# A change to a kernel

A Trainium2 kernel in raw Bass. Each change is traced through the code before it is run; then its result is given, and at the end why.

## The inputs

From the reference program:

~~~python
kernel_name = 'mk_flamingo_gated_d2_seqx_r4_c89df9'
~~~

The reference program's inputs, by name, type and shape:

~~~text
x: float32 [8, 112, 512]
ctx_512: float32 [8, 375, 128]
g_xattn: float32 [2]
g_ffn: float32 [2]
L0_xattn_Wq: float32 [2048, 512]
L0_xattn_w_kc_q: float32 [16, 128, 384]
L0_xattn_w_kc_kv: float32 [16, 128, 128]
L0_xattn_W_qr: float32 [16, 384, 64]
L0_xattn_W_kr: float32 [16, 128, 64]
L0_xattn_Wo: float32 [512, 2048]
L0_ffn_w1: float32 [2048, 512]
L0_ffn_b1: float32 [2048]
L0_ffn_w2: float32 [512, 2048]
L0_ffn_b2: float32 [512]
L1_xattn_Wq: float32 [2048, 512]
L1_xattn_w_kc_q: float32 [16, 128, 384]
L1_xattn_w_kc_kv: float32 [16, 128, 128]
L1_xattn_W_qr: float32 [16, 384, 64]
L1_xattn_W_kr: float32 [16, 128, 64]
L1_xattn_Wo: float32 [512, 2048]
L1_ffn_W0: float32 [2048, 512]
L1_ffn_bias0: float32 [2048]
L1_ffn_W1: float32 [512, 2048]
L1_ffn_bias1: float32 [512]
~~~

## The kernel

This version passes the check below. Parts that the changes do not touch are left out, as marked.

~~~python
from contextlib import ExitStack
import concourse.bass as bass
from concourse import mybir
ALU = mybir.AluOpType
ACT = mybir.ActivationFunctionType
AX_X = mybir.AxisListType.X
F32 = mybir.dt.float32
F16 = mybir.dt.float16
BF16 = mybir.dt.bfloat16
ds = bass.ds
P = 128
B, S, D = 8, 112, 512
L, DC = 375, 128
# ... lines 14 to 18 left out
LC, LP = 3, L // 3
# ... lines 20 to 27 left out
W_SCALE = 64.0
M_SCALE = 1024.0
P_SCALE = 2.0 ** 14
KV_SCALE = 64.0
# ... lines 32 to 108 left out
def flamingo(nc, x_d, out_d, w, tab):
    with ExitStack() as ctx:
# ... lines 111 to 130 left out
        rinv = sb("rinv", [P, 2, 2], F32)
        SCRATCH = 17152
        arena = sb("arena", [P, 22528], F32)
        scratch = sb("scratch", [P, SCRATCH], F32)
# ... lines 135 to 195 left out
        ps = ctx.enter_context(nc.psum_tensor("ps", [P, 8, 512], F32))
# ... lines 197 to 253 left out
        def norm_apply(dve, m, t, x):
# ... lines 255 to 257 left out
            nc.vector.tensor_scalar(xn_sb[:, t % 2, :], x[:, t, :], n_mv[:, t, 0:1],
                                    n_rstd[:, t:t + 1], ALU.subtract,
                                    ALU.mult).then_inc(m.normed, 1)
# ... lines 261 to 268 left out
        def norm_high(act, m, t, bank):
            act.wait_ge(m.turned, t + 1)
            nc.scalar.activation(xnT[:, 0, :, t * P:(t + 1) * P],
                                 ps[:, bank, :].rearrange("p (c n) -> p c n", c=DK),
                                 ACT.Copy).then_inc(m.high, 1)
        def norm_low(dve, m, t, bank):
            dve.wait_ge(m.high, t + 1)
            nc.vector.tensor_tensor(xnT[:, 1, :, t * P:(t + 1) * P],
                                    ps[:, bank, :].rearrange("p (c n) -> p c n", c=DK),
                                    xnT[:, 0, :, t * P:(t + 1) * P],
                                    ALU.subtract).then_inc(m.low, 1)
# ... lines 280 to 288 left out
        KV_ROWS = ((0, 112), (112, LP))
# ... lines 290 to 307 left out
        def start_gpsimd(pool):
# ... lines 309 to 314 left out
            for c in range(LC):
                nc.gpsimd.tensor_tensor(kvn[0:LP, :, c, :], kvraw[0:LP, :, c, :],
                                        ropek[0:LP, 0, c:c + 1, :].to_broadcast([LP, B, DC]),
                                        ALU.mult)
                for lo, hi in ((0, DC // 2), (DC // 2, 0)):
                    last = nc.gpsimd.tensor_tensor(
                        kvt[0:LP, :, c, lo:lo + DC // 2], kvraw[0:LP, :, c, hi:hi + DC // 2],
                        ropek[0:LP, 1, c:c + 1, lo:lo + DC // 2].to_broadcast([LP, B, DC // 2]),
                        ALU.mult)
            last.then_inc(kv_chain, 1)
            pool.wait_ge(kv_chain, 1)
            for b in range(0, B, 2):
                nc.gpsimd.tensor_tensor(kvn[0:LP, b:b + 2], kvn[0:LP, b:b + 2],
                                        kvt[0:LP, b:b + 2], ALU.add).then_inc(kv_roped, 1)
        def start_vector(dve):
# ... lines 330 to 340 left out
            nc.vector.tensor_scalar(gscaled[:, :], gates[:, 0:2], 1.0 / W_SCALE, None, ALU.mult)
# ... lines 342 to 348 left out
        def kv_turn(pe, b):
# ... lines 350 to 353 left out
            for c in range(LC):
                last = nc.tensor.transpose(ps[:, 6 + b % 2, c * LP:(c + 1) * LP],
                                           kvn[0:LP, b, c, :], ident[0:LP, 0:LP])
            last.then_inc(kv_turned, 1)
        def kv_halves(act, b):
            act.wait_ge(kv_turned, b + 1)
            nc.scalar.activation(kvT[:, 0, b * L:(b + 1) * L], ps[:, 6 + b % 2, 0:L],
                                 ACT.Copy).then_inc(kv_high, 1)
        def kvn_high(act, b):
            act.wait_ge(kv_roped, b // 2 + 1)
            nc.scalar.activation(kvn_hi[0:LP, b:b + 2], kvn[0:LP, b:b + 2], ACT.Copy,
                                 scale=KV_SCALE).then_inc(kvn_halved, 1)
        def kvn_low(dve, b):
            dve.wait_ge(kvn_halved, b // 2 + 1)
            nc.vector.scalar_tensor_tensor(
                kvn_lo[0:LP, b:b + 2].rearrange("p b c d -> p (b c d)"),
                kvn[0:LP, b:b + 2].rearrange("p b c d -> p (b c d)"), KV_SCALE,
                kvn_hi[0:LP, b:b + 2].rearrange("p b c d -> p (b c d)"),
                ALU.mult, ALU.subtract).then_inc(kvn_split, 1)
        def kv_lows(dve, b):
            dve.wait_ge(kv_high, b + 1)
            nc.vector.tensor_tensor(kvT[:, 1, b * L:(b + 1) * L], ps[:, 6 + b % 2, 0:L],
                                    kvT[:, 0, b * L:(b + 1) * L],
                                    ALU.subtract).then_inc(kv_low, 1)
# ... lines 378 to 380 left out
        def attention(layer):
# ... lines 382 to 414 left out
            turn_high = sem(f"{tag}_transposed_high")
            turn_out = sem(f"{tag}_transposed_out")
# ... lines 417 to 462 left out
            turn_ps = ps[:, 6:8, :].rearrange("p a b -> p (a b)")[:, 0:LC * 288]\
# ... lines 464 to 478 left out
            with nc.Block() as block:
# ... lines 480 to 496 left out
                def _(pe):
                    def scores(p, s):
# ... lines 499 to 504 left out
                        for i, (a, b) in enumerate(((qr_hi, kr_hi), (qr_hi, kr_lo), (qr_lo, kr_hi))):
                            for hh in range(2):
                                rows = slice(hh * R, (hh + 1) * R)
                                last = nc.tensor.matmul(scores_ps[:, hh, 0:L], a[rows, s, :],
# ... lines 509 to 522 left out
                    def turn(p, s):
                        pe.wait_ge(prob_done, nth(p, B, s))
                        pe.wait_ge(turn_out, nth(p, B, s))
                        for c in range(LC):
                            for hh in range(2):
                                last = nc.tensor.transpose(
                                    turn_ps[0:LP, c, hh * S:(hh + 1) * S],
                                    prob[0:S, s % 2, hh, c * LP:(c + 1) * LP], ident[0:S, 0:S])
                        last.then_inc(turn_done, 1)
                    def weigh(it, slot):
                        p, s = batch(it, slot, 3)
                        pe.wait_ge(turn_out, nth(p, B, s) + 1)
# ... lines 535 to 537 left out
                        for c in range(LC):
                            cols = slice(c * 2 * S, (c + 1) * 2 * S)
                            for i, (kv, pr) in enumerate(((kvn_hi, probT_hi), (kvn_hi, probT_lo),
                                                          (kvn_lo, probT_hi))):
                                last = nc.tensor.matmul(bank(it, ("S", slot))[:, 0:2 * S],
                                                        kv[0:LP, s, c, :],
                                                        pr[0:LP, s % 2, cols],
# ... lines 545 to 557 left out
                    def group(p, g):
# ... lines 559 to 565 left out
                        q, hh = pair_of(p, g), n % 2
# ... lines 567 to 571 left out
                        if kind == "A":
                            pe.wait_ge(split_lo, nth(q, 2, 0))
                            cols = slice((n // 2) * HALF, (n // 2 + 1) * HALF)
                            last = three(out[:, 0:HALF],
                                         [lambda c, v=v: v[:, c, hh * K:(hh + 1) * K]
# ... lines 577 to 588 left out
                        if kind == "B":
# ... lines 590 to 592 left out
                            last = three(out[:, 0:HALF],
                                         [lambda c, v=v: v[:, hh, j * P:(j + 1) * P]
# ... lines 595 to 603 left out
                                    last = nc.tensor.matmul(out[cols, 0:HALF], wqr[:, c, cols],
                                                            roped[:, h, c, :],
                                                            start=(c == 0), stop=(c == QK - 1))
                        if kind == "G":
                            pe.wait_ge(raw["qr"], nth(q, 1, 0) * 32)
                            for c in range(QK):
                                last = nc.tensor.transpose(out[:, c * P:(c + 1) * P],
                                                           raw_qr[:, c * P:(c + 1) * P], eye)
                        if kind == "R":
                            pe.wait_ge(raw["qr"], nth(q, 1, 0) * 32)
                            last = nc.tensor.transpose(out[:, 0:2 * R], raw_qr[:, DCQ:DCQ + DC],
                                                       eye)
                        if kind == "U":
                            pe.wait_ge(raw["kckv"], nth(q, 1, 0) * 16)
                            pe.wait_ge(raw["wo"], nth(q, 1, 0) * 16)
                            last = nc.tensor.matmul(out, raw_kckv[:, hh, :], raw_wo[:, hh, :],
                                                    start=True, stop=True)
                        if kind == "W":
                            pe.wait_ge(raw["kcq"], nth(q, 1, 0) * 16)
                            pe.wait_ge(group_out, nth_group(q, ("G", 0)))
                            for h in range(2):
                                cols = slice(h * R, (h + 1) * R)
                                for c in range(QK):
                                    at_k = (h * QK + c) * K
                                    last = nc.tensor.matmul(out[:, cols],
                                                            raw_kcq[:, at_k:at_k + K],
                                                            wqr[:, c, cols],
                                                            start=(c == 0), stop=(c == QK - 1))
                        if kind == "M":
                            pe.wait_ge(raw["wq"], nth(q, 1, 0) * 16)
                            pe.wait_ge(group_out, nth_group(q, ("W", 0)))
                            for c in range(DK):
                                for h in range(2):
                                    at_q = h * D + c * P
                                    last = nc.tensor.matmul(
                                        out[:, (2 * c + h) * R:(2 * c + h + 1) * R],
                                        raw_wq[:, at_q:at_q + P], w_sb[:, h * R:(h + 1) * R],
                                        start=True, stop=True)
                        last.then_inc(group_done, 1)
                    def iteration(p, slots=range(B)):
                        for s in slots:
                            for g in TENSOR[layer][s]:
                                if g[0] == "X":
                                    if is_batch(p):
                                        scores(p, s)
                                elif g[0] == "T":
                                    if is_batch(batch(p, s, 2)[0]):
                                        turn(*batch(p, s, 2))
                                elif g[0] not in MARKS and runs(p, g):
                                    group(p, g)
                            if layer == 0 and first(p):
                                for b in kv_behind.get(s, ()):
                                    kv_turn(pe, b)
                    if layer == 0:
                        start_tensor(pe)
                    pe.sem_inc(group_done, N_THIS)
                    pe.sem_inc(turn_done, 2)
                    pe.sem_inc(sum_done, 2)
                    iteration(-1)
                    pe.wait_ge(group_out, NG)
                    if layer == 0:
                        pe.wait_ge(kv_low, B)
                    iteration(0)
                    with pe.Fori(1, PAIRS - 1) as p:
                        iteration(p)
                    iteration(PAIRS - 1)
                    iteration(PAIRS, range(3))
                @block.scalar
                def _(act):
                    def exps(p, s):
                        act.wait_ge(max_done, nth(p, B, s))
                        act.wait_ge(turn_done, nth(p, B, s))
                        for hh in range(2):
                            last = nc.scalar.activation(
                                prob[0:S, s % 2, hh, :], scores_ps[0:S, hh, 0:L], ACT.Exp,
                                bias=mxn[0:S, s % 2, hh:hh + 1],
                                accum_out=rsum[0:S, s % 2, hh:hh + 1])
                        last.then_inc(exp_done, 1)
                    def turned_out(p, s):
                        act.wait_ge(turn_done, nth(p, B, s) + 2)
                        act.wait_ge(sum_done, nth(p, B, s))
                        nc.scalar.activation(
                            probT_hi[0:LP, s % 2, :].rearrange("p (c n) -> p c n", c=LC),
                            turn_ps[0:LP, :, 0:2 * S], ACT.Copy,
                            scale=P_SCALE).then_inc(turn_high, 1)
                    def sums_high(p, s, slot):
                        act.wait_ge(sum_done, nth(p, B, s) + 2)
                        nc.scalar.activation(ctx_hi[:, ds(2 * p, 2), s * S:(s + 1) * S],
                                             sums_ps(slot), ACT.Copy,
                                             scale=1.0 / (P_SCALE * KV_SCALE)).then_inc(sum_high, 1)
                    def keys_out(p, g):
                        q, b = pair_of(p, g), g[1]
                        act.wait_ge(k_done, nth(q, B, b))
                        if not (first(p) or (isinstance(q, int) and q == 0 and b < 2)):
                            act.wait_ge(k_ready, nth(q, B, b - 2))
                        nc.scalar.activation(kr[:, b % 2, 0:L], bank(p, g)[:, 0:L], ACT.Copy,
                                             scale=1.0 / W_SCALE).then_inc(k_out, 1)
                    def group_hi(p, g):
                        if g[0] == "S":
                            sums_high(*batch(p, g[1], 3), g[1])
                        if g[0] == "K":
                            keys_out(p, g)
                        if g[0] not in SPLIT_KINDS:
                            return
                        q = pair_of(p, g)
                        act.wait_ge(group_done, nth_group(q, g))
                        if g[0] == "U":
                            nc.scalar.activation(u_hi[:, ds(2 * q + g[1], 1), :],
                                                 bank(p, g)[:, None, :], ACT.Copy,
                                                 scale=W_SCALE).then_inc(group_high, 1)
                        else:
                            src, hi, _, scale = pieces(p, g)
                            nc.scalar.activation(hi, src, ACT.Copy, scale=scale)\
                                .then_inc(group_high, 1)
                    def weights_high(q, n):
                        name = ("wq", "kcq")[n]
                        act.wait_ge(raw[name], nth(q, 1, 0) * 16)
                        if not (isinstance(q, int) and q == 0):
                            act.wait_ge(group_done, nth_group(q - 1, (("A", 3), ("B", 3, 3))[n]))
                        if n == 0:
                            dst, src = wq_hi.rearrange("p c n -> p (c n)"), raw_wq
                        else:
                            dst, src = kcq_hi.rearrange("p c n -> p (c n)"), raw_kcq
                        nc.scalar.activation(dst, src, ACT.Copy,
                                             scale=W_SCALE).then_inc(split_hi, 1)
                    def iteration(p, slots=range(B)):
                        for s in slots:
                            for g in SCALAR[layer][s]:
                                if g[0] == "T":
                                    if is_batch(batch(p, s, 2)[0]):
                                        turned_out(*batch(p, s, 2))
                                elif g[0] == "E":
                                    if is_batch(p):
                                        exps(p, s)
                                elif g[0] == "H":
                                    if is_batch(p + 1):
                                        weights_high(p + 1, g[1])
                                elif g[0] == "V":
                                    if is_batch(p):
                                        absolute(p, g[1])
                                elif g[0] not in MARKS and runs(p, g):
                                    group_hi(p, g)
                            if layer == 0 and first(p):
                                for b in kv_behind.get(s, ()):
                                    kv_halves(act, b)
                                    if b % 2:
                                        kvn_high(act, b - 1)
                    def load_abs(p, i):
                        act.dma_start(wabs[:, i % 2:i % 2 + 1, :],
                                      w["w12"][ds(p, 1), :, i * ABS_W:(i + 1) * ABS_W]
                                      .rearrange("a p n -> p a n")).then_inc(abs_loaded[i % 2], 16)
                    def absolute(p, i):
                        if not (isinstance(p, int) and p == PAIRS - 1 and i == 3):
                            if not (isinstance(p, int) and p == 0 and i == 0):
                                act.wait_ge(w_absed, 4 * p + i)
                            load_abs(*((p, i + 1) if i < 3 else (p + 1, 0)))
                        act.wait_ge(abs_loaded[i % 2], 32 * p + 16 * (i // 2) + 16)
                        nc.scalar.activation(wabs[:, i % 2, :], wabs[:, i % 2, :], ACT.Abs,
                                             accum_out=asum[:, ds(4 * p + i, 1)])\
                            .then_inc(w_absed, 1)
                    if layer == 0:
                        start_scalar(act)
                        load_abs(0, 0)
                    else:
                        act.preload_act_table(ACT.Exp)
                    act.sem_inc(exp_done, 1)
                    act.sem_inc(group_high, sum(g in split_order for g in this))
                    iteration(-1)
                    iteration(0)
                    with act.Fori(1, PAIRS - 1) as p:
                        iteration(p)
                    iteration(PAIRS - 1)
                    iteration(PAIRS, range(3))
                @block.vector
                def _(dve):
                    def maxima(p, s):
                        dve.wait_ge(scores_done, nth(p, B, s))
                        nc.vector.tensor_reduce(mxn[0:S, s % 2, :], scores_ps[0:S, :, 0:L],
                                                AX_X, ALU.max, negate=True).then_inc(max_done, 1)
                    def reciprocals(p, s):
                        dve.wait_ge(exp_done, nth(p, B, s) + 1)
                        nc.vector.reciprocal(rinv[0:S, s % 2, :],
                                             rsum[0:S, s % 2, :]).then_inc(recip_done, 1)
                        if layer == 0:
                            return
                        dve.wait_ge(recip_done, nth(p, B, s))
                        for hh in range(2):
                            last = nc.vector.tensor_scalar(
                                prob[0:S, s % 2, hh, :], prob[0:S, s % 2, hh, :],
                                rinv[0:S, s % 2, hh:hh + 1], None, ALU.mult)
                        last.then_inc(prob_done, 1)
                    def sums_low(p, s, slot):
                        dve.wait_ge(sum_high, nth(p, B, s))
                        nc.vector.scalar_tensor_tensor(
                            ctx_lo[:, ds(2 * p, 2), s * S:(s + 1) * S], sums_ps(slot),
                            1.0 / (P_SCALE * KV_SCALE),
                            ctx_hi[:, ds(2 * p, 2), s * S:(s + 1) * S],
                            ALU.mult, ALU.subtract).then_inc(sum_out, 1)
                    def rope(p, q, g):
                        _, u, j = g
                        src = bank(p, g)[:, 0:HALF].rearrange("p (b n) -> p b n", b=B // 2)
                        for dst, t in (((roped[:, u % 2, 0], 0), (turned[:, 1], 4)),
                                       ((roped[:, u % 2, 1], 1), (turned[:, 0], 3)),
                                       ((roped[:, u % 2, 2], 2),),
                                       ((turned[:, 2], 5),))[j]:
                            last = nc.vector.tensor_tensor(
                                dst.rearrange("p (b n) -> p b n", b=B // 2), src,
                                ropeq[:, t:t + 1, :].to_broadcast([P, B // 2, S]), ALU.mult)
                        return last
                    def group_lo(p, g):
                        kind, n = g[0], g[1]
                        if kind == "S":
                            sums_low(*batch(p, n, 3), n)
                            return
                        if kind == "K":
                            return
                        q = pair_of(p, g)
                        if kind in SPLIT_KINDS:
                            dve.wait_ge(group_high, nth_split(q, g))
                            if kind == "U":
                                h = ds(2 * q + n, 1)
                                nc.vector.scalar_tensor_tensor(
                                    u_lo[:, h, :], bank(p, g)[:, None, :], W_SCALE, u_hi[:, h, :],
                                    ALU.mult, ALU.subtract).then_inc(group_out, 1)
                            else:
                                src, hi, lo, scale = pieces(p, g)
                                nc.vector.scalar_tensor_tensor(
                                    lo, src, scale, hi, ALU.mult,
                                    ALU.subtract).then_inc(group_out, 1)
                            return
                        dve.wait_ge(group_done, nth_group(q, g))
                        if kind == "G":
                            nc.vector.tensor_copy(wqr.rearrange("p c n -> p (c n)"),
                                                  bank(p, g)[:, 0:DCQ]).then_inc(group_out, 1)
                        if kind == "W":
                            nc.vector.tensor_copy(w_sb, bank(p, g)[:, 0:2 * R])\
                                .then_inc(group_out, 1)
                        if kind == "B":
                            if g[2] in (0, 3) and not (first(p) and n == 0):
                                dve.wait_ge(rope_add, nth(q, 8, 2 * (n - 1) + g[2] // 3))
                            rope(p, q, g).then_inc(group_out, 1)
                    def turned_low(p, s):
                        dve.wait_ge(turn_high, nth(p, B, s))
                        nc.vector.scalar_tensor_tensor(
                            probT_lo[0:LP, s % 2, :].rearrange("p (c n) -> p c n", c=LC),
                            turn_ps[0:LP, :, 0:2 * S], P_SCALE,
                            probT_hi[0:LP, s % 2, :].rearrange("p (c n) -> p c n", c=LC),
                            ALU.mult, ALU.subtract).then_inc(turn_out, 1)
                    def weights_low(q, n):
                        dve.wait_ge(split_hi, nth(q, 2, n))
                        hi, lo, src = ((wq_hi, wq_lo, raw_wq), (kcq_hi, kcq_lo, raw_kcq))[n]
                        nc.vector.scalar_tensor_tensor(
                            lo.rearrange("p c n -> p (c n)"), src, W_SCALE,
                            hi.rearrange("p c n -> p (c n)"), ALU.mult,
                            ALU.subtract).then_inc(split_lo, 1)
                    def iteration(p, slots=range(B)):
                        for s in slots:
                            for g in VECTOR[layer][s]:
                                if g[0] == "X":
                                    if is_batch(p):
                                        maxima(p, s)
                                elif g[0] == "T":
                                    if is_batch(batch(p, s, 2)[0]):
                                        turned_low(*batch(p, s, 2))
                                    if layer == 0 and isinstance(p, int) and p == 0 and s < B // 2:
                                        kvn_low(dve, 2 * s)
                                elif g[0] == "N":
                                    if is_batch(p):
                                        reciprocals(p, s)
                                elif g[0] == "L":
                                    if is_batch(p + 1):
                                        weights_low(p + 1, g[1])
                                elif g[0] not in MARKS and runs(p, g):
                                    group_lo(p, g)
                            if layer == 0 and first(p):
                                for b in kv_behind.get(s, ()):
                                    kv_lows(dve, b)
                    if layer == 0:
                        start_vector(dve)
                    dve.sem_inc(turn_out, 1)
                    dve.sem_inc(group_out, N_THIS)
                    iteration(-1)
                    iteration(0)
                    with dve.Fori(1, PAIRS - 1) as p:
                        iteration(p)
                    iteration(PAIRS - 1)
                    iteration(PAIRS, range(3))
                @block.gpsimd
                def _(pool):
                    def add(q, u, second):
                        pool.wait_ge(group_out, nth_group(q, ("B", u, 3 if second else 1)))
                        rows = slice(2, 3) if second else slice(0, 2)
                        nc.gpsimd.tensor_tensor(roped[:, u % 2, rows], roped[:, u % 2, rows],
                                                turned[:, rows], ALU.add).then_inc(rope_add, 1)
                    def keys_split(q, b):
                        pool.wait_ge(k_out, nth(q, B, b))
                        pool.sem_inc(taken, 1)
                        nc.gpsimd.tensor_copy(kr_hi[:, b % 2, 0:L], kr[:, b % 2, 0:L])\
                            .then_inc(k_high, 1)
                        pool.wait_ge(k_high, nth(q, B, b))
                        nc.gpsimd.tensor_tensor(kr_lo[:, b % 2, 0:L], kr[:, b % 2, 0:L],
                                                kr_hi[:, b % 2, 0:L],
                                                ALU.subtract).then_inc(k_ready, 1)
                    def normalise(p, s):
                        pool.wait_ge(recip_done, nth(p, B, s))
                        pool.sem_inc(taken, 1)
# ... lines 910 to 916 stand in the diff
                            for g in GPSIMD[layer][s]:
                                if g[0] == "N":
                                    if is_batch(p):
                                        normalise(p, s)
                                elif g[0] == "B" and runs(p, g):
                                    add(pair_of(p, g), g[1], g[2] == 3)
                                elif g[0] == "K" and runs(p, g):
                                    keys_split(pair_of(p, g), g[1])
                    if layer == 0:
                        start_gpsimd(pool)
                        pool.wait_ge(n0.turned, NT)
                    nc.gpsimd.memset(qr_hi[:, :, S:P], 0.0)
                    nc.gpsimd.memset(qr_lo[:, :, S:P], 0.0).then_inc(padded, 1)
                    iteration(-1)
                    iteration(0)
                    with pool.Fori(1, PAIRS - 1) as p:
                        iteration(p)
                    iteration(PAIRS - 1)
        f0_small = stat[:, 160:216].rearrange("p (a b) -> p a b", b=8)
        v1, r1, v2, r2, gs, m1, fac = [f0_small[:, i, 0:NT] for i in range(7)]
        nws = stat[:, 94:96]
        xq_early = xn_sb[:, :, :].rearrange("p a b -> p (a b)").bitcast(BF16)\
            .rearrange("p (t d) -> p t d", d=D)
        N_EARLY = 4
        f0_var = sem("f0_variances")
        f0_rstd1 = sem("f0_rstd1")
        f0_rstd2 = sem("f0_rstd2")
        xq_done = sem("f0_xq")
        def f0_rstd(pool, i, lo, hi):
            pool.wait_ge(f0_var, 2 * i + 1)
            nc.gpsimd.tensor_tensor(r1[:, lo:hi], v1[:, lo:hi], half_neg[:, lo:hi],
                                    ALU.pow).then_inc(f0_rstd1, 1)
            pool.wait_ge(f0_var, 2 * i + 2)
            nc.gpsimd.tensor_tensor(r2[:, lo:hi], v2[:, lo:hi], half_neg[:, lo:hi],
                                    ALU.pow).then_inc(f0_rstd2, 1)
        def f0_scales(dve, link, i, lo, hi):
            a, b, c, d, g, m_, f = [v[:, lo:hi] for v in (v1, r1, v2, r2, gs, m1, fac)]
            nc.vector.tensor_scalar(a, f0_mv[:, lo:hi, 1], EPS, None, ALU.add).then_inc(f0_var, 1)
            link(nc.vector.tensor_scalar(nws, wscale, -1.0 / 127.0, None, ALU.mult))
            dve.wait_ge(f0_rstd1, i + 1)
            link(nc.vector.tensor_tensor(c, b, b, ALU.mult))
            link(nc.vector.tensor_tensor(c, c, f0_mv[:, lo:hi, 1], ALU.mult))
            nc.vector.tensor_scalar(c, c, EPS, None, ALU.add).then_inc(f0_var, 1)
            dve.wait_ge(f0_rstd2, i + 1)
            link(nc.vector.tensor_tensor(d, b, d, ALU.mult))
            link(nc.vector.tensor_tensor(m_, f0_amax[:, lo:hi], d, ALU.mult))
            link(nc.vector.tensor_scalar(m_, m_, EPS, None, ALU.max))
            link(nc.vector.reciprocal(g, m_))
            link(nc.vector.scalar_tensor_tensor(g, g, 127.0, d, ALU.mult, ALU.mult))
            nc.vector.tensor_scalar(f, m_, nws[:, 0:1], None, ALU.mult)
        def f0_quantise(link, t, xq):
            link(nc.vector.tensor_scalar(xc[:, t, :], xc[:, t, :], gs[:, t:t + 1], MAGIC, ALU.mult,
                                         ALU.add))
            nc.vector.tensor_scalar(xq, xc[:, t, :], MAGIC, 127.0, ALU.subtract,
                                    ALU.min).then_inc(xq_done, 1)
        f0_mv = stat[:, 112:112 + 2 * NT].rearrange("p (t k) -> p t k", k=2)
        f0_amax = stat[:, 128:128 + NT]
        wscale = stat[:, 106:108]
        def out_projection(layer, x_from):
            tag = f"o{layer}"
            x_in = sem(f"{tag}_x_in")
            done = sem(f"{tag}_projected")
            added = sem(f"{tag}_added")
            wload = [sem(f"{tag}_w_loaded{i}") for i in range(2)]
            wused = sem(f"{tag}_w_used")
            high = sem(f"{tag}_w_high")
            summed = sem(f"{tag}_summed")
            total = sem(f"{tag}_total")
            chain = sem(f"{tag}_chain")
            m = Norm(f"n{layer + 1}o") if layer == 1 else None
            asum2 = stat[:, 104:106]
            thr = stat[:, 108:110]
            nthr = stat[:, 110:112]
            with nc.Block() as block:
                @block.sync
                def _(sp):
                    sp.dma_start(x_sb, x_from).then_inc(x_in, 16)
                    if layer == 0:
                        for n in range(2 * WC):
                            if n >= 2:
# ... lines 997 to 1041 left out
                def _(dve):
# ... lines 1043 to 1047 left out
                    def add(t):
# ... lines 1049 to 1051 left out
                        nc.vector.scalar_tensor_tensor(x_sb[:, t, :], ps[:, t % 2, :],
                                                       gscaled[:, layer:layer + 1], x_sb[:, t, :],
                                                       ALU.mult, ALU.add).then_inc(added, 1)
# ... lines 1055 to 1060 left out
                        link(nc.vector.tensor_scalar(xc[:, t, :], x_sb[:, t, :], f0_mv[:, t, 0:1],
                                                     None, ALU.subtract))
                        link(nc.vector.tensor_reduce(f0_amax[:, t:t + 1], xc[:, t, :], AX_X,
                                                     ALU.max, apply_absolute_value=True))
                    def ternary(n):
# ... lines 1066 to 1072 left out
                        nc.vector.scalar_tensor_tensor(wtern[g][:, c, :], wraw[:, n % 2, :],
                                                       nthr[:, g:g + 1], junk[:, 0, :], ALU.is_lt,
                                                       ALU.subtract).then_inc(wused, 1)
                    def low_half(c):
                        dve.wait_ge(high, c + 1)
                        nc.vector.scalar_tensor_tensor(wsplit_lo[:, c, :], wraw[:, c % 2, :],
                                                       W_SCALE, wsplit_hi[:, c, :], ALU.mult,
                                                       ALU.subtract).then_inc(wused, 1)
                    if layer == 0:
# ... lines 1082 to 1086 left out
                        link(nc.vector.tensor_scalar(wscale, ps[:, 2, 0:2], 1.0 / (D * F), 1e-8,
                                                     ALU.mult, ALU.max))
                        nc.vector.tensor_scalar(thr, wscale, 0.5, None, ALU.mult)
                        link(nc.vector.tensor_scalar(nthr, wscale, -0.5, None, ALU.mult))
# ... lines 1091 to 1107 left out
                def _(act):
                    if layer == 1:
                        for c in range(WC):
                            act.wait_ge(wload[c % 2], 16 * (c // 2 + 1))
                            nc.scalar.activation(wsplit_hi[:, c, :], wraw[:, c % 2, :], ACT.Copy,
                                                 scale=W_SCALE).then_inc(high, 1)
                        for t in range(NT):
                            norm_high(act, m, t, 4 + t % 2)
        def ffn0():
# ... lines 1117 to 1152 left out
            with nc.Block() as block:
# ... lines 1154 to 1163 left out
                def _(pool):
                    f0_rstd(pool, 1, NT - 1, NT)
                    pool.wait_ge(s_b2, 16)
                    nc.gpsimd.tensor_scalar(b2, b2, gates[:, 2:3], None, ALU.mult)\
                        .then_inc(b2_done, 1)
                    pool.wait_ge(b2_done, 1)
                    def quantise(t):
# ... lines 1171 to 1174 left out
                        nc.gpsimd.tensor_scalar(h_sb[:, t % 3, :], h_sb[:, t % 3, :],
                                                sc[:, t, QSCALE:QSCALE + 1], MAGIC, ALU.mult,
# ... lines 1177 to 1186 left out
                def _(dve):
# ... lines 1188 to 1192 left out
                    def front(t):
                        if t >= 3:
                            dve.wait_ge(hq_done, t - 2)
                        for n in range(4):
                            dve.wait_ge(up_done, 4 * t + n + 1)
                            nc.vector.scalar_tensor_tensor(
                                h_sb[:, t % 3, n * 512:(n + 1) * 512], ps[:, n, :],
                                fac[:, t:t + 1], b1[:, n * 512:(n + 1) * 512], ALU.mult,
                                ALU.add).then_inc(h_done, 1)
                    def mean(t):
                        s = sc[:, t, :]
                        dve.wait_ge(gelu_done, t + 1)
                        nc.vector.tensor_scalar(s[:, NMEAN:NMEAN + 1], s[:, SUM:SUM + 1], -1.0 / F,
                                                None, ALU.mult).then_inc(h_mean, 1)
                    def scale(t):
                        s = sc[:, t, :]
                        dve.wait_ge(squared, t + 1)
                        nc.vector.tensor_scalar(s[:, VEPS:VEPS + 1], s[:, SQUARES:SQUARES + 1],
                                                1.0 / F, EPS, ALU.mult, ALU.add).then_inc(h_var, 1)
# ... lines 1212 to 1215 left out
                        link(nc.vector.tensor_scalar(s[:, MAXN:MAXN + 1], s[:, AMAX:AMAX + 1],
                                                     s[:, RSTD:RSTD + 1], EPS, ALU.mult, ALU.max))
                        link(nc.vector.reciprocal(s[:, RECIP:RECIP + 1], s[:, MAXN:MAXN + 1]))
                        nc.vector.scalar_tensor_tensor(s[:, QSCALE:QSCALE + 1],
                                                       s[:, RECIP:RECIP + 1], 127.0,
                                                       s[:, RSTD:RSTD + 1], ALU.mult,
                                                       ALU.mult).then_inc(hscale, 1)
                        nc.vector.tensor_scalar(s[:, FACTOR:FACTOR + 1], s[:, MAXN:MAXN + 1],
                                                nws[:, 1:2], gates[:, 2:3], ALU.mult, ALU.mult)
                    def rounded(t):
# ... lines 1226 to 1228 left out
                        nc.vector.tensor_scalar(hq[:, t % 2, :], h_sb[:, t % 3, :], MAGIC, 127.0,
                                                ALU.subtract, ALU.min).then_inc(hq_done, 1)
                    def finish(t):
                        dve.wait_ge(down_done, t + 1)
                        dve.wait_ge(xb_done, t + 1)
                        nc.vector.scalar_tensor_tensor(x_sb[:, t, :], ps[:, 7, :],
                                                       sc[:, t, FACTOR:FACTOR + 1], x_sb[:, t, :],
                                                       ALU.mult, ALU.add).then_inc(xout, 1)
# ... lines 1237 to 1239 left out
                    for k in range(NT + 5):
# ... lines 1241 to 1246 left out
                        if 0 <= k - 1 < NT:
                            scale(k - 1)
# ... lines 1249 to 1315 left out
                def _(act):
                    act.preload_act_table(ACT.Gelu)
                    def xqT_out(t):
                        act.wait_ge(xqT_ps, t + 1)
                        nc.scalar.activation(xqT[:, t % 2].rearrange("p c n -> p (c n)"),
                                             psb[:, 4 * 1024:4 * 1024 + D],
                                             ACT.Copy).then_inc(xqT_sb, 1)
                    xqT_out(0)
                    xqT_out(1)
                    for k in range(NT + 5):
# ... lines 1326 to 1343 left out
                        if 0 <= k - 2 < NT:
# ... lines 1345 to 1348 left out
                            nc.scalar.activation(hqT[:, t % 2].rearrange("p c n -> p (c n)"),
                                                 psb[:, 5 * 1024:5 * 1024 + F],
                                                 ACT.Copy).then_inc(hqT_sb, 1)
                        if 0 <= k - 5 < NT:
                            norm_high(act, m, k - 5, 4)
        def ffn1():
# ... lines 1355 to 1369 left out
            with nc.Block() as block:
# ... lines 1371 to 1414 left out
                def _(act):
# ... lines 1416 to 1418 left out
                    def gelu(j, f, bank):
                        act.wait_ge(up_done, j * FK + f + 1)
                        nc.scalar.activation(dT[:, ds(f, 1), j * HALF:(j + 1) * HALF],
                                             ps[:, bank:bank + 1, 0:HALF], ACT.Gelu,
                                             bias=bias0[:, ds(f, 1)],
                                             scale=1.0 / W_SCALE).then_inc(gelu_done, 1)
                    with act.Fori(0, FK // 8) as g:
                        for i in range(8):
                            gelu(0, 8 * g + i, i % 4)
                            if i % 4 == 0:
                                act.wait_ge(w_loaded[i // 4], 16 * g + 16)
                                nc.scalar.activation(w1_hi[:, ds(2 * g + i // 4, 1), :],
                                                     wraw[:, i // 4:i // 4 + 1, :], ACT.Copy,
                                                     scale=W_SCALE).then_inc(high, 1)
# ... lines 1433 to 1436 left out
                def _(dve):
                    dve.sem_inc(rounded, 2)
                    for c in range(WC):
                        dve.wait_ge(high, c + 1)
                        nc.vector.scalar_tensor_tensor(w1_lo[:, c, :], wraw[:, c % 2, :], W_SCALE,
                                                       w1_hi[:, c, :], ALU.mult,
                                                       ALU.subtract).then_inc(w_used, 1)
                    dve.wait_ge(b_loaded, 16)
                    for t in range(NT):
# ... lines 1446 to 1448 left out
                        nc.vector.scalar_tensor_tensor(e16[:, t % 2, :], ps[:, 4 + t % 2, :],
                                                       1.0 / W_SCALE, b1, ALU.mult,
                                                       ALU.add).then_inc(rounded, 1)
                        dve.wait_ge(rounded, t + 3)
                        nc.vector.scalar_tensor_tensor(x_sb[:, t, :], e16[:, t % 2, :],
                                                       gates[:, 3:4], x_sb[:, t, :], ALU.mult,
# ... lines 1455 to 1461 left out
def kernel(**inputs):
# ... lines 1463 to 1468 left out
    arrays["ctx"] = con(i["ctx_512"].reshape(B, LC, LP, DC).transpose(2, 0, 1, 3))
# ... lines 1470 to 1510 left out
    const["ropek"] = con(np.stack([cos_k, sin_k]).reshape(2, LC, LP, DC).transpose(2, 0, 1, 3))
# ... lines 1512 to 1524 left out
~~~

## The check

Each version is built for the chip and then run in the instruction-level simulator with its race detector on. The run must end, and the outputs must be finite and agree with the reference within bounds. A version can fail by a data race, a semaphore race, a deadlock, NaN or inf, wrong values, a read of memory that it has not written, or a refusal by the build. The simulator fills memory that was never written with NaN and refuses most reads of bytes that still belong to an earlier tile.

## Change 1, to the kernel above

~~~diff
--- before.py
+++ after.py
@@ -910,7 +910,7 @@
                         for hh in range(2):
                             last = nc.gpsimd.tensor_scalar(
                                 prob[0:S, s % 2, hh, :], prob[0:S, s % 2, hh, :],
-                                rinv[0:S, s % 2, hh:hh + 1], None, ALU.mult)
+                                rinv[0:S, s % 2, hh:hh + 1], P_SCALE, ALU.mult, ALU.mult)
                         last.then_inc(prob_done, 1)
                     def iteration(p, slots=range(B)):
                         for s in slots:
~~~

### Trace

1. The diff has one hunk, in the GpSimd function `normalise`. The `nc.gpsimd.tensor_scalar` on `prob[0:S, s % 2, hh, :]` gets a second scalar `P_SCALE` and a second operation `ALU.mult`, in place of `None`. Buffers: `prob` (in place) and `rinv` (read). Semaphores `recip_done`, `taken` and `prob_done`, and all shapes and indices, stay as they were.

2. Is the operand form legal? The first scalar is a [112, 1] pointer into `rinv`, which is F32, and the second is the immediate 2^14 = 16384. The same engine already runs `nc.gpsimd.tensor_scalar(h_sb[:, t % 3, :], h_sb[:, t % 3, :], sc[:, t, QSCALE:QSCALE + 1], MAGIC, ALU.mult, ...`, which is a pointer followed by an immediate. All operands are in SBUF: `rinv` comes from `sb(...)`, and `prob` was already read and written here by GpSimd. `P_SCALE` is a module constant, so the name resolves. Nothing for the build to object to appears.

3. Does ordering move? The instruction count is the same: two per batch, with `prob_done` incremented by the last. `recip_done` is still awaited at `nth(p, B, s)` before `rinv` is read. The pair hh = 0, 1 writes disjoint slices, and each instruction reads only its own slice plus `rinv`. The Trainium skill's GPSIMD page warns that cores are not ordered from one Pool instruction to the next, but each partition here is read and written by the core that owns it, and hh = 1 reads nothing that hh = 0 wrote. No new race or wait arises.

4. Which layers execute it? In `reciprocals`, `if layer == 0: return` comes before the Vector multiplication, so in layer 0 nothing printed on Vector increments `prob_done`. `turn` waits `pe.wait_ge(prob_done, nth(p, B, s))`, and `normalise` supplies that. So layer 0 passes through the changed line. In layer 1 the Vector code multiplies by `rinv` alone, unchanged. The `GPSIMD` table is left out, but layer 0 is enough.

5. What value does `prob` now hold? Exp writes e^(score − max) per row and `rsum` its sum; `rinv` is the reciprocal. Formerly each row summed to 1. Now each row sums to 16384. With L = 375, the mean entry is about 43.7, and every row's largest entry is at least that.

6. Does something downstream take the factor back out? `turn` transposes `prob` into `turn_ps` through `ident`, without scaling. `turned_out` then writes `probT_hi` with `ACT.Copy, scale=P_SCALE`, so the scale is applied a second time. `turned_low` multiplies by `P_SCALE` again and subtracts `probT_hi`. The exit divides once: `scale=1.0 / (P_SCALE * KV_SCALE)` in `sums_high`, and the same constant in `sums_low`. No printed line divides by a second `P_SCALE`, and `rsum` is used only for the reciprocal. The context of layer 0 is therefore at least 16384 times too large, if it stays finite.

7. Does it stay finite? Entries of `probT_hi` are now p · 2^28. The largest p in any row is at least 1/375, giving at least 2^28 / 375, or about 715,800. The declaration of `probT_hi` is left out. The printed design is a hi/lo split with scales 64, 1024 and 2^14; 2^14 · 1 = 16384 sits just below the fp16 maximum of 65504, and `F16` is defined. A power-of-two scale of that kind serves fp16's narrow range and would gain nothing in bf16. With fp16, every row has at least one entry above 65504, so `probT_hi` receives inf.

8. What follows from an inf? `probT_lo` = finite · P_SCALE − inf = −inf. `weigh` accumulates `(kvn_hi, probT_hi), (kvn_hi, probT_lo), (kvn_lo, probT_hi)` into the same bank. For a nonzero key value, inf and −inf of opposite sign meet and give NaN. This occurs in the first batch of pair 0, and every later batch repeats it. If the type were bf16, the values would stay finite here with a 2^14 error, and later fp16 splits such as `ctx_hi` could still overflow.

9. Weighing: ordering, build legality and memory coverage are untouched. The duplicated scale is certain on every schedule. Since the deliberate fit of 2^14 to fp16 points to overflow in `probT_hi`, the forecast is inf then NaN, with finite wrong values as the lesser alternative should the hidden type be wider.

Verdict before the run: it produces NaN or inf (chance of passing: 2 in 100).

### Result

The version produced NaN or inf.

~~~text
NonfiniteError: scratch has 82307 nonfinite elements, 97.98452380952381%
~~~

## Trying a fix

Steps 6 and 7 hold. The message's 84000 elements fit `probT_hi[0:LP, s % 2, :]`, 125 x 672, likely in `scratch`; 82307 overflow. The factor must enter once: both normalisers should carry it, `turned_out` and `turned_low` neither, so layer 1 keeps the same exit scale.

~~~diff
--- before.py
+++ after.py
@@ -685,6 +685,5 @@
                         nc.scalar.activation(
                             probT_hi[0:LP, s % 2, :].rearrange("p (c n) -> p c n", c=LC),
-                            turn_ps[0:LP, :, 0:2 * S], ACT.Copy,
-                            scale=P_SCALE).then_inc(turn_high, 1)
+                            turn_ps[0:LP, :, 0:2 * S], ACT.Copy).then_inc(turn_high, 1)
                     def sums_high(p, s, slot):
                         act.wait_ge(sum_done, nth(p, B, s) + 2)
@@ -791,5 +790,5 @@
                             last = nc.vector.tensor_scalar(
                                 prob[0:S, s % 2, hh, :], prob[0:S, s % 2, hh, :],
-                                rinv[0:S, s % 2, hh:hh + 1], None, ALU.mult)
+                                rinv[0:S, s % 2, hh:hh + 1], P_SCALE, ALU.mult, ALU.mult)
                         last.then_inc(prob_done, 1)
                     def sums_low(p, s, slot):
@@ -847,5 +846,5 @@
                         nc.vector.scalar_tensor_tensor(
                             probT_lo[0:LP, s % 2, :].rearrange("p (c n) -> p c n", c=LC),
-                            turn_ps[0:LP, :, 0:2 * S], P_SCALE,
+                            turn_ps[0:LP, :, 0:2 * S], 1.0,
                             probT_hi[0:LP, s % 2, :].rearrange("p (c n) -> p c n", c=LC),
                             ALU.mult, ALU.subtract).then_inc(turn_out, 1)
~~~

Each probability now meets 2^14 once, before the transpose, and the exit divides it out once, in both layers. Entries stay at or below about 16384, below 65504. A power of two leaves the mantissas alone. Instruction counts and semaphores are unchanged. The remaining risk is a left-out reader of `prob`, or a left-out type of `prob` that changes the rounding; both look unlikely. Chance of passing: 93 in 100.

The patched version passed the check.

The run confirms the cure as a whole, though not on a chip: the surplus factor is gone, no order is added, and the GpSimd fold is kept. Layer 1's Vector line now carries the factor too. Choosing the scale by layer in `turned_out` and `turned_low` would also do. No hunk ran alone. That `probT_hi` is fp16 and lies in `scratch` rests on left-out lines.

## Why change 1 failed

The deciding rule comes from the code: the factor must enter once, because `scale=1.0 / (P_SCALE * KV_SCALE)` removes it once. Before the change, `None` as the second scalar in both normalisers left that one entry to `turned_out` and `turned_low`, which both layers share.

A chip would be harmed too (not run): whatever it does on fp16 overflow, the surplus 2^14 is never divided out.

The trace in hindsight. The forecast was right. Step 6 decided it, and step 7 supplied the overflow, though its "just below" is loose: 16384 is a quarter of 65504.

Step 7 rested on a guess, because the declaration of `probT_hi` is left out. The result speaks strongly for fp16, since a bf16 tile would hold p · 2^28 finite. Its bound of one overflow per row is true but low: 2^28 / 375 is already the average entry, roughly eleven times 65504. An entry overflows once p passes about 0.00024, so a share near 98% is no surprise.

Step 8's meeting of inf and −inf comes later than the overflow in `probT_hi` that the message likely reports, so the run does not show it. Step 4 rested on the unseen `GPSIMD` table, and the results agree with it.

To carry over. When a scale is folded into an earlier operation, follow the value through every later copy, high/low split and final division, in each layer that shares them. Count the factor once, and compare the scaled typical value with the range of the narrow tile that stores it.
